# A change to a kernel

A Trainium2 kernel in raw Bass. Each change is traced through the code before it is run; then its result is given, and at the end why.

## The inputs

From the reference program:

~~~python
kernel_name = 'mk_xattn_seq_d2_seqx_r4_f3f353'
~~~

The reference program's inputs, by name, type and shape:

~~~text
x: float32 [8, 100, 512]
ctx_2048: float32 [8, 361, 512]
L0_xattn_w_q: float32 [512, 512]
L0_xattn_w_k: float32 [512, 512]
L0_xattn_w_v: float32 [512, 512]
L0_xattn_w_o: float32 [512, 512]
L0_xattn_alpha: float32 []
L1_xattn_ln1_scale: float32 [512]
L1_xattn_ln1_offset: float32 [512]
L1_xattn_wq1: float32 [512, 2048]
L1_xattn_bq1: float32 [2048]
L1_xattn_wk1: float32 [512, 2048]
L1_xattn_bk1: float32 [2048]
L1_xattn_wv1: float32 [512, 2048]
L1_xattn_bv1: float32 [2048]
L1_xattn_wo1: float32 [2048, 512]
L1_xattn_bo1: float32 [512]
L1_xattn_bias_k1: float32 [1, 1, 16, 128]
L1_xattn_bias_v1: float32 [1, 1, 16, 128]
L1_xattn_ln2_scale: float32 [512]
L1_xattn_ln2_offset: float32 [512]
L1_xattn_wq2: float32 [512, 2048]
L1_xattn_bq2: float32 [2048]
L1_xattn_wk2: float32 [512, 2048]
L1_xattn_bk2: float32 [2048]
L1_xattn_wv2: float32 [512, 2048]
L1_xattn_bv2: float32 [2048]
L1_xattn_wo2: float32 [2048, 512]
L1_xattn_bo2: float32 [512]
L1_xattn_bias_k2: float32 [1, 1, 16, 128]
L1_xattn_bias_v2: float32 [1, 1, 16, 128]
L1_xattn_ln_mlp_scale: float32 [512]
L1_xattn_ln_mlp_offset: float32 [512]
L1_xattn_w_fc1: float32 [512, 2048]
L1_xattn_b_fc1: float32 [2048]
L1_xattn_w_fc2: float32 [2048, 512]
L1_xattn_b_fc2: float32 [512]
~~~

## The kernel

This version passes the check below. Parts that the changes do not touch are left out, as marked.

~~~python
from contextlib import ExitStack
import numpy as np
import concourse.bass as bass
from concourse import mybir
F32 = mybir.dt.float32
F32R = mybir.dt.float32r
ACT = mybir.ActivationFunctionType
ALU = mybir.AluOpType
AX_X = mybir.AxisListType.X
P = 128
B, L, D = 8, 100, 512
S = 361
T = S + 1
H = 16
DC = D // P
HALVES = 2
TURNS = HALVES
NB = B // HALVES
N = NB * L
NQ = N // 2
CH = 121
CHUNKS = [(0, CH), (CH, CH), (2 * CH, T - 2 * CH)]
LAYERS = 2
FB = 16
# ... lines 25 to 35 left out
PT_STEP = BLK + 1
# ... lines 37 to 39 left out
PIECES = {
    "start": "q0 q1 k0 q2 k1 k2",
# ... lines 42 to 56 left out
ORDER = [piece for place in PLACES for piece in pieces(place)]
W_AT = {piece: i for i, piece in enumerate(ORDER)}
OUTPUTS = {"q": 1, "k": DC, "v": 1, "o": DC}
R_AT = {piece: sum(OUTPUTS[kind] for kind, _ in ORDER[:i]) for i, piece in enumerate(ORDER)}
R_LAYER = sum(OUTPUTS[kind] for kind, _ in ORDER)
W_LAYER = len(ORDER)
WBUFS = 4
# ... lines 64 to 85 left out
def made_in_order():
    def products(place):
        return [("y", R_AT[piece] + m) for piece in pieces(place) for m in range(OUTPUTS[piece[0]])]
    def attended(k, b):
        return [("u", U_AT[k, b] + part) for part in range(PARTS[k])]
    order, before = products("start"), []
    for k, b in STEPS:
        order += products((k, b, "a")) + products((k, b, "m")) + before + products((k, b, "b"))
        before = attended(k, b)
# ... lines 95 to 99 left out
def build(nc, xT_d, ctxT_d, ctx_d, l0w_d, alpha_d, head_w_d, cols_d, rows_d, norm_d, mlp_w_d, mlp_b_d, out_d):
    s0_d = nc.dram_tensor("s0_scratch", (H * N,), F32).ap()
    diff_d = nc.dram_tensor("diff_scratch", (LAYERS * H, P), F32).ap()
    dv_d = nc.dram_tensor("dv_scratch", (2, LAYERS * H * P), F32).ap()
    with ExitStack() as ctx:
# ... lines 105 to 119 left out
        mlp_b = sb("mlp_b", [P, FB])
        k_dot = sb("k_dot", [P, LAYERS * H])
        s0_bias = sb("s0_bias", [H, LAYERS])
        w0_hi, w0_lo = split("w0", [P, DC, LAYERS * H])
        s0_cols = sb("s0_cols", [P, len(BLOCKS), NB])
        xT = sb("xT", [P, DC, N])
        h_hi, h_lo = split("h", [P, DC, N])
# ... lines 127 to 133 left out
        with ExitStack() as norm:
            sb("before_norm", [P, DC * RING], F32, norm)
            cen = sb("cen", [P, 2, DC, NQ], F32, norm)
            with ExitStack() as squares:
                sq = sb("sq", [P, 2, DC, NQ], F32, squares)
            y_out = sb("y_out", [P, DC, N], F32, norm)
        with ExitStack() as single:
            q2_hi, q2_lo = split("q2", [P, DC, N], single)
            with ExitStack() as before_batches:
                l0w = [sb(f"l0w{j}", [P, DC, D], F32, before_batches) for j in range(4)]
            with ExitStack() as batches:
                x1 = sb("x1", [P, DC, N], F32, batches)
                x1_hi, x1_lo = split("x1", [P, DC, N], batches)
# ... lines 147 to 151 left out
            with ExitStack() as after_queries:
                x0_out = sb("x0_out", [P, DC, N], F32, after_queries)
# ... lines 154 to 161 left out
        with ExitStack() as mlp:
            x_next = sb("x_next", [P, DC, N], F32, mlp)
            sb("before_norm_too", [P, DC * (RING - N)], F32, mlp)
            sb("norm_space", [P, 2 * 9 * NQ], F32, mlp)
            sb("before_g", [P, 2 * N], F32, mlp)
            g_hi, g_lo = split("g", [P, 2, N], mlp)
            mlp_stage2 = sb("mlp_stage2", [P, 2, D], F32, mlp)
            sb("before_w1", [P, NB * RING - 2 * D], F32, mlp)
            w1_hi, w1_lo = split("w1", [P, 2, D], mlp)
# ... lines 171 to 175 left out
        with ExitStack() as layer_start:
            s0_rows = sb("s0_rows", [H, N], F32, layer_start)
# ... lines 178 to 184 left out
        aside_hi, aside_lo = split("aside", [P, N])
# ... lines 186 to 189 left out
        w_hi, w_lo = zip(*[split(f"wbuf{j}", [P, D]) for j in range(WBUFS)])
        stage = [sb(f"stage{j}", [P, D]) for j in range(STAGES)]
        w0 = sb("w0", [P, DC, LAYERS * H])
        psum = ctx.enter_context(nc.psum_tensor("psum", [P, 8, 512], F32))
        bank = [psum[:, j, :] for j in range(8)]
        S_BANK, PT_BANK, M_BANK = 0, 2, 3
# ... lines 196 to 213 left out
        norm_ld, n_mean, n_cen, n_sq, n_var, n_sd, n_rstd, n_scaled, n_hi, n_lo = sems(
            "norm_ld n_mean n_cen n_sq n_var n_sd n_rstd n_scaled n_hi n_lo")
        stage_ld = [sem(f"stage_ld{j}") for j in range(STAGES)]
        w_hi_s, stage_free = sems("w_hi_s stage_free")
        s0_mm, s0_row, s0_out, s0_ld = sems("s0_mm s0_row s0_out s0_ld")
        dv_hi_s, dv_lo_s, dv_out = sems("dv_hi_s dv_lo_s dv_out")
        dv_ld = [sem(f"dv_ld{j}") for j in range(2)]
        y_mm, y_hi, y_done = sems("y_mm y_hi y_done")
# ... lines 222 to 224 left out
        w1_hi_s, w2_hi_s, w1_ready, w2_ready = sems("w1_hi_s w2_hi_s w1_ready w2_ready")
        g_mm, g_gelu, g_hi_s, g_lo_s, m_mm, m_add = sems("g_mm g_gelu g_hi_s g_lo_s m_mm m_add")
# ... lines 227 to 230 left out
        def chunk(ap, c):
            return ap[:, c * P:(c + 1) * P]
        def attended(turn):
            return ((h_hi, h_lo), (x1_hi, x1_lo))[turn]
        def piece(n):
            return slice(n * NQ, (n + 1) * NQ)
        def batch(b):
            return slice(b * L, (b + 1) * L)
        def slot(h):
            return slice(h % SLOTS * L, (h % SLOTS + 1) * L)
        def columns(ap):
            return ap.rearrange("p (b q) -> p b q", q=L)
        def made_queries(h):
            if h in ASIDE:
                return columns(aside_hi[:, :]), columns(aside_lo[:, :])
            return a_hi[:, DC - 1, :, slot(h)], a_lo[:, DC - 1, :, slot(h)]
        def ring(f, rows):
            return slice(f % RING, f % RING + rows)
        def ring_parts(k):
            f0, f1 = BLOCKS[UNITS[k][0]][0], sum(BLOCKS[UNITS[k][-1]])
            turn = min(f1, (f0 // RING + 1) * RING)
            return [(0, turn - f0, ring(f0, turn - f0))] + [(turn - f0, f1 - f0, ring(turn, f1 - turn))] * (f1 > turn)
        def pt_columns(k, x):
            f0, rows = BLOCKS[UNITS[k][x]]
            start = f0 - BLOCKS[UNITS[k][0]][0]
            return slice(start, start + rows)
        def later_out(j, turn, m):
            n = (0, DC, 2 * DC)[j + turn] + m
            return n, bank[1 + n % 3][:, 0:N]
        def norm_at(half, l):
            return half * (LAYERS + 1) + l
        BETWEEN = norm_at(1, 0)
# ... lines 263 to 269 stand in the diff
            return j * 2 + n + 1
        def n_chunks(j, n, c):
            return (j * 2 + n) * DC + c + 1
        def mlp_out(m):
            return bank[(2, 3, 4, 7)[m]][:, 0:N]
        block = ctx.enter_context(nc.Block())
        @block.sync
        def _(sp):
            def load_ctx_columns(use, b):
                sp.dma_start(c_in[:, :, b * T:(b + 1) * T], ctxT_d[use % TURNS * NB + b]).then_inc(ct_ld[b], 16)
            def load_ctx_rows(use, b):
                rows = ctx_d[use % TURNS * NB + b].rearrange("(t p) d -> p t d", p=CH)
                sp.dma_start(r_in[0:CH, 3 * b:3 * b + 3, :], rows).then_inc(cr_ld[b], 16)
            def load_stage(use, src):
                sp.dma_start(stage[use % STAGES][:, :], src).then_inc(stage_ld[use % STAGES], 16)
            def load_key_weights(i):
                if i < KEYS_BEFORE:
                    wait(sp, kw_sum, i - KEYS + 1)
                    sp.dma_start(kb[i % KEYS][:, :], diff_d[i].partition_broadcast(P)).then_inc(kb_ld[i % KEYS], 16)
                    sp.dma_start(key_stage[i % KEYS][:, :], head_w_d[i * 4 + KINDS.index("q")])\
                      .then_inc(kb_ld[i % KEYS], 16)
                else:
                    sp.wait_ge(kw_sum, i)
                    sp.dma_start(kb_late[:, :], diff_d[i].partition_broadcast(P)).then_inc(late_ld, 16)
                    sp.dma_start(key_stage_late[:, :], head_w_d[i * 4 + KINDS.index("q")]).then_inc(late_ld, 16)
            def load_weights(ph, i):
# ... lines 296 to 341 left out
            def load_bias_rows(ph, pair):
                if pair >= 2:
                    sp.wait_ge(y_mm, ph * R_LAYER + R_AT["v", 2 * pair - 3] + 1)
                elif ph > 0:
                    sp.wait_ge(y_mm, ph * R_LAYER)
# ... lines 347 to 353 left out
            for half in range(HALVES):
                for l in range(LAYERS):
# ... lines 356 to 362 left out
                    sp.dma_start(s0_d.rearrange("(h n) -> h n", n=N), s0_rows[:, :]).then_inc(s0_out, 16)
# ... lines 364 to 366 left out
                    rows1 = s0_d[whole * BLK * NB:H * N].rearrange("(p b) -> p b", b=NB)
# ... lines 368 to 379 left out
                for fb in range(FB):
# ... lines 381 to 384 left out
                    elif fb == 2:
                        sp.wait_ge(y_mm, (ph + 1) * R_LAYER)
                        if half + 1 < HALVES:
                            sp.dma_start(x_next[:, :, :], out_d[1]).then_inc(xn_ld, 16)
                    elif fb >= 4:
                        sp.wait_ge(w2_ready, half * FB + fb - 3)
# ... lines 391 to 396 left out
                for m in range(DC):
                    sp.wait_ge(m_add, half * FB * DC + (DC * (FB - 1) + m + 1))
# ... lines 399 to 401 left out
        def _(pool):
# ... lines 403 to 427 left out
            def split_weights(ph, i):
                use = ph * W_LAYER + i
                held = stage[use % STAGES][:, :]
                hi, lo = w_hi[i % WBUFS][:, :], w_lo[i % WBUFS][:, :]
                pool.wait_ge(stage_ld[use % STAGES], use // STAGES * 16 + 16)
                if i >= WBUFS:
                    user = ORDER[i - WBUFS]
                    pool.wait_ge(y_mm, ph * R_LAYER + R_AT[user] + OUTPUTS[user[0]])
                elif ph > 0:
                    user = ORDER[W_LAYER - WBUFS + i]
                    pool.wait_ge(y_mm, (ph - 1) * R_LAYER + R_AT[user] + OUTPUTS[user[0]])
                copy(hi, held).then_inc(w_hi_s, 1)
                pool.wait_ge(w_hi_s, ph * W_LAYER + i + 1)
                nc.gpsimd.tensor_tensor(lo, held, hi.bitcast(F32), ALU.subtract).then_inc(stage_free, 1)
# ... lines 442 to 446 left out
            for half in range(HALVES):
                for l in range(LAYERS):
                    ph = half * LAYERS + l
                    for i in range(W_LAYER):
                        if norm_at(half, l) == BETWEEN and i == STAGES:
                            pool.wait_ge(n_lo, n_chunks(BETWEEN, 0, DC - 1))
# ... lines 453 to 459 left out
                            nc.gpsimd.memset(pb3[:, :, :].bitcast(F32), 0.0).then_inc(rows_clear, 1)
                        split_weights(ph, i)
                pool.wait_ge(y_mm, ph * R_LAYER + R_AT["v", H - 1] + 1)
                def w1_low(k):
                    pool.wait_ge(w1_hi_s, half * FB + k + 1)
                    nc.gpsimd.tensor_tensor(w1_lo[:, k % 2, :], mlp_stage[k % 4][:, 0, :],
                                            w1_hi[:, k % 2, :].bitcast(F32), ALU.subtract).then_inc(w1_ready, 1)
                def w2_low(k):
                    pool.wait_ge(w2_hi_s, half * FB + k + 1)
                    nc.gpsimd.tensor_tensor(w2_lo[:, k % 2, :], mlp_stage[k % 4][:, 1, :],
                                            w2_hi[:, k % 2, :].bitcast(F32), ALU.subtract).then_inc(w2_ready, 1)
                again = half + 1 < HALVES
                w1_low(0)
                w2_low(0)
                w1_low(1)
                for fb in range(FB):
                    if fb + 2 < FB:
                        w1_low(fb + 2)
                    if fb + 1 < FB:
                        w2_low(fb + 1)
                    if again and fb in CTX_ROWS_AT:
                        ctx_rows_lo(TURNS, CTX_ROWS_AT.index(fb))
        @block.tensor
        def _(pe):
            def mm3(out, a_h, a_l, x_hi, x_lo, start=True, stop=True):
# ... lines 485 to 499 stand in the diff
                return mm
            def key_bias():
                pe.wait_ge(kdot_done, 1)
                pe.wait_ge(lu_copied, TURNS * NB)
                for l in range(LAYERS):
                    mm = pe.matmul(bank[7][0:H, l:l + 1], k_dot[:, l * H:(l + 1) * H], mean_w[:, 0:1])
                mm.then_inc(b0_mm, 1)
            def single_head():
                def weights(j, c):
                    pe.wait_ge(l0w_ld[j * DC + c], 32)
                    for g in range(DC):
                        mm = pe.matmul(bank[j * DC + g], chunk(l0w[2 * j][:, c, :], g), l0w[2 * j + 1][:, c, :],
                                       start=(c == 0), stop=(c == DC - 1))
                        if c == DC - 1:
                            mm.then_inc(lw_mm, 1)
                def queries0():
                    pe.wait_ge(x_lo_s, 1)
                    pe.wait_ge(lw_lo, DC)
                    for m in range(DC):
                        product(bank[m][:, 0:N], lambda c: chunk(qk_hi[:, c, :], m), lambda c: chunk(qk_lo[:, c, :], m),
                                lambda c: h_hi[:, c, :], lambda c: h_lo[:, c, :]).then_inc(lq_mm, 1)
                def queries1(m):
                    n, out = later_out(0, 0, m)
                    pe.wait_ge(x_lo_s, 2)
                    wait(pe, lr_done, n - 2)
                    product(out, lambda c: chunk(qk_hi[:, c, :], m), lambda c: chunk(qk_lo[:, c, :], m),
                            lambda c: x1_hi[:, c, :], lambda c: x1_lo[:, c, :]).then_inc(lr_mm, 1)
                def outputs(turn, m):
# ... lines 528 to 531 left out
                    product(out, lambda c: chunk(vo_hi[:, c, :], m), lambda c: chunk(vo_lo[:, c, :], m),
                            lambda c: u_hi[:, c, :], lambda c: u_lo[:, c, :]).then_inc(lr_mm, 1)
                def scores0(g):
# ... lines 535 to 542 left out
                    product(bank[4 + g % 2][0:L, 0:T], lambda c: q2_hi[:, c, batch(b)], lambda c: q2_lo[:, c, batch(b)],
                            lambda c: c_hi[:, c, ctx_b], lambda c: c_lo[:, c, ctx_b]).then_inc(ls_mm, 1)
                def turn_probs0(g):
# ... lines 546 to 549 left out
                    for t, (t0, rows) in enumerate(CHUNKS):
                        mm = pe.transpose(bank[6][0:rows, t * L:(t + 1) * L], prob0[0:L, g % 2, t0:t0 + rows], ident[0:L, 0:L])
                    mm.then_inc(lp_mm, 1)
                def attend0(g):
# ... lines 554 to 559 left out
                    for t, (_, rows) in enumerate(CHUNKS):
                        mm = mm3(bank[7][0:L, :], p0_hi[0:rows, g % 2, t, :], p0_lo[0:rows, g % 2, t, :],
                                 r_hi[0:rows, 3 * b + t, :], r_lo[0:rows, 3 * b + t, :], start=(t == 0), stop=(t == 2))
                    mm.then_inc(lu_mm, 1)
                def turned(g):
                    pe.wait_ge(lu_copied, g + 1)
                    wait(pe, lu_lo, g)
                    for m in range(DC):
                        mm = pe.transpose(bank[0][:, m * L:(m + 1) * L], chunk(u_rows[0:L, g % 2, :], m), ident[0:L, 0:L])
                    mm.then_inc(lt_mm, 1)
                for c in range(DC):
                    weights(0, c)
                for c in range(DC - 1):
                    weights(1, c)
                queries0()
                weights(1, DC - 1)
# ... lines 576 to 621 left out
            def mean_sums(j, x, added):
                for c in range(DC):
                    added(c)
                    for n in range(2):
                        mm = pe.matmul(mean_of(j, n), mean_w[:, :], x[:, c, piece(n)], start=(c == 0), stop=(c == DC - 1))
                        if c == DC - 1:
                            mm.then_inc(n_mean, 1)
            def keep_busy(count, out=bank[4]):
                for _ in range(count):
                    pe.matmul(out[:, 0:P], mean_w[:, :], mean_w[:, :], start=True, stop=True)
            def square_sums(j):
                if j == BETWEEN:
                    pe.wait_ge(n_cen, n_chunks(j, 1, DC - 1))
                else:
                    keep_busy(BUSY_AT_CENTRE)
                for n in range(2):
                    for c in range(DC):
                        pe.wait_ge(n_sq, n_chunks(j, n, c))
                        mm = pe.matmul(var_of(j, n), mean_w[:, :], sq[:, n, c, :], start=(c == 0), stop=(c == DC - 1))
                    mm.then_inc(n_var, 1)
            def layer(half, l):
                ph = half * LAYERS + l
                j = norm_at(half, l)
                if j != BETWEEN:
                    if ph == 0:
                        mean_sums(j, xT, lambda c: pe.wait_ge(lr_done, 2 * DC + max(c, 1) + 1))
                    else:
                        mean_sums(j, xT, lambda c: pe.wait_ge(y_done, (ph - 1) * R_LAYER + R_AT["o", H - 1] + c + 1))
                    square_sums(j)
                    keep_busy(BUSY_AT_ROOTS)
                def free_bank(kind, n):
                    at = M_AT[kind, n] - MBUFS
                    if at >= 0:
                        user, before = MADE[at]
                        if user == "y":
                            pe.wait_ge(y_done, ph * R_LAYER + before + 1)
                        else:
                            pe.wait_ge(u_lo, ph * U_LAYER + before + 1)
                    return made_bank(kind, n)
                def output(kind, h, m=0):
                    return free_bank("y", R_AT[kind, h] + m)[:, 0:N]
                def weights(kind, h):
# ... lines 664 to 682 stand in the diff
                            lambda c: h_hi[:, c, :], lambda c: h_lo[:, c, :]).then_inc(y_mm, 1)
                def through_keys(h):
                    hi, lo = weights("k", h)
                    pe.wait_ge(y_done, ph * R_LAYER + R_AT["q", h] + 1)
                    q_hi, q_lo = made_queries(h)
                    for m in range(DC):
                        mm3(output("k", h, m), chunk(hi, m), chunk(lo, m), q_hi, q_lo).then_inc(y_mm, 1)
                def values(h):
                    k = UNIT_OF[h]
                    last = ph * U_LAYER + U_AT[k, NB - 1]
                    pe.wait_ge(pb_hi, ph * len(STEPS) + STEPS.index((k, NB - 1)) + 1)
                    pe.wait_ge(pb_lo, ph * len(STEPS) + STEPS.index((k, NB - 1)) + 1)
                    hi, lo = weights("v", h)
                    out = output("v", h)
                    for c in range(DC):
                        if c % (DC // PARTS[k]) == 0:
                            pe.wait_ge(u_lo, last + c * PARTS[k] // DC + 1)
                        mm3(out, chunk(hi, c), chunk(lo, c), a_hi[:, c, :, slot(h)], a_lo[:, c, :, slot(h)],
                            start=(c == 0), stop=False)
                    pe.wait_ge(dv_ld[h // 2 % 2], (ph * (H // 4) + h // 4 + 1) * 48)
                    pe.matmul(out, dv3[:, h // 2 % 2, h % 2 * P:(h % 2 + 1) * P], pb3[:, :, slot(h)], start=False, stop=True)\
                        .then_inc(y_mm, 1)
                def project(h):
                    hi, lo = weights("o", h)
                    pe.wait_ge(y_done, ph * R_LAYER + R_AT["v", h] + 1)
                    for m in range(DC):
                        mm3(output("o", h, m), chunk(hi, m), chunk(lo, m), a_hi[:, 0, :, slot(h)], a_lo[:, 0, :, slot(h)])\
                            .then_inc(y_mm, 1)
# ... lines 711 to 713 left out
                def scores(k, b, x):
# ... lines 715 to 720 left out
                    product(bank[S_BANK + i % 2][0:rows, 0:T], lambda c: a_hi[:, c, b, ring(f0, rows)],
                            lambda c: a_lo[:, c, b, ring(f0, rows)], lambda c: c_hi[:, c, ctx_b],
                            lambda c: c_lo[:, c, ctx_b]).then_inc(s_mm, 1)
                def turn_probs(k, b, x):
                    i = S_AT[k, b, x]
                    rows = BLOCKS[UNITS[k][x]][1]
                    pe.wait_ge(s_norm, ph * S_LAYER + i + 1)
                    turn = ph * S_LAYER + T_AT[k, b, x]
                    if T_AT[k, b, x] == 0:
                        pe.wait_ge(s0_row, ph + 1)
                    wait(pe, pt_lo, turn)
                    for t, (t0, t_rows) in enumerate(CHUNKS):
                        mm = pe.transpose(bank[PT_BANK][0:t_rows, t * PT_STEP:t * PT_STEP + rows],
                                          prob[0:rows, i % 2, t0:t0 + t_rows], ident[0:rows, 0:rows])
                    mm.then_inc(pt_mm, 1)
                def attend(k, b):
                    wide = BLOCKS[UNITS[k][-1]][0] + BLOCKS[UNITS[k][-1]][1] - BLOCKS[UNITS[k][0]][0]
                    pe.wait_ge(pt_lo, ph * S_LAYER + T_AT[k, b, len(UNITS[k]) - 1] + 1)
                    per = DC // PARTS[k]
                    for m in range(DC):
                        part = m // per
                        if m % per == 0:
                            held = free_bank("u", U_AT[k, b] + part)
                        out = held[:, m % per * wide:(m % per + 1) * wide]
                        for t, (_, rows) in enumerate(CHUNKS):
                            mm = mm3(out, chunk(r_hi[0:rows, 3 * b + t, :], m), chunk(r_lo[0:rows, 3 * b + t, :], m),
# ... lines 747 to 756 stand in the diff
                pe.wait_ge(ct_lo_s, (TURNS + 2 * half) * NB)
                pe.wait_ge(cr_lo_s, (TURNS + half) * NB)
                before = None
                for k, b in STEPS:
                    last = None if before is None else (*before, len(UNITS[before[0]]) - 1)
                    if k in LATE and b == 0:
                        scores(k, b, 0)
                        turn_probs(*last)
                        scores(k, b + 1, 0)
                        attend(*before)
                        turn_probs(k, b, 0)
                        run_pieces((k, b, "b"))
                        scores(k, b, 1)
                    elif k in LATE and b == 1:
                        run_pieces((k, b, "a"))
                        scores(k, b, 1)
                        turn_probs(*last)
                        run_pieces((k, b, "m"))
                        attend(*before)
                        turn_probs(k, b, 0)
                        run_pieces((k, b, "b"))
                    else:
                        scores(k, b, 0)
                        if before is not None:
                            turn_probs(*last)
                        run_pieces((k, b, "a"))
                        scores(k, b, 1)
                        if before is not None:
                            attend(*before)
                        turn_probs(k, b, 0)
                        run_pieces((k, b, "b"))
                        if len(UNITS[k]) == 3 and b == 0:
                            turn_probs(k, b, 1)
                            scores(k, b, 2)
                        elif len(UNITS[k]) == 3:
                            scores(k, b, 2)
                            turn_probs(k, b, 1)
                    before = k, b
                run_pieces("last turn")
                turn_probs(*before, len(UNITS[before[0]]) - 1)
                keep_busy(BUSY_AT_LAST_TURN, bank[S_BANK + S_LAYER % 2])
                attend(*before)
                run_pieces("end")
            def mlp_block(half):
                ph = half * LAYERS + LAYERS - 1
                j = norm_at(half, LAYERS)
                again = half + 1 < HALVES
                mean_sums(j, xT, lambda c: pe.wait_ge(y_done, ph * R_LAYER + R_AT["o", H - 1] + c + 1))
                square_sums(j)
                if again:
                    pe.wait_ge(xn_ld, 16)
# ... lines 808 to 828 stand in the diff
                    pe.wait_ge(w2_ready, half * FB + fb + 1)
                    pe.wait_ge(g_lo_s, half * FB + fb + 1)
                    for m in range(DC):
                        if fb > 0:
                            pe.wait_ge(m_add, (half * FB + fb - 1) * DC + m + 1)
                        mm3(mlp_out(m), chunk(w2_hi[:, fb % 2, :], m), chunk(w2_lo[:, fb % 2, :], m),
                            g_hi[:, fb % 2, :], g_lo[:, fb % 2, :]).then_inc(m_mm, 1)
                    if again and fb == SQUARES_AFTER:
                        square_sums(BETWEEN)
            single_head()
            for half in range(HALVES):
                for l in range(LAYERS):
                    layer(half, l)
                mlp_block(half)
        @block.scalar
        def _(act):
            def copy(out, in_):
                return nc.scalar.activation(out, in_, ACT.Copy)
            def ctx_columns_hi(use, b):
                ctx_b = slice(b * T, (b + 1) * T)
                act.wait_ge(ct_ld[b], use * 16 + 16)
                copy(c_hi[:, :, ctx_b], c_in[:, :, ctx_b]).then_inc(ct_hi_s, 1)
            def ctx_rows_hi(use, b):
                at = slice(3 * b, 3 * b + 3)
                act.wait_ge(cr_ld[b], use * 16 + 16)
                copy(r_hi[0:CH, at, :], r_in[0:CH, at, :]).then_inc(cr_hi_s, 1)
            def single_head():
# ... lines 856 to 859 left out
                def weights_hi(j):
                    for g in range(j * DC, j * DC + DC):
                        act.wait_ge(lw_mm, g + 1)
                        copy((qk_hi, vo_hi)[j][:, g % DC, :], bank[g]).then_inc(lw_hi, 1)
                def queries0_hi(m):
                    act.wait_ge(lq_mm, m + 1)
                    copy(q2_hi[:, m, :], bank[m][:, 0:N]).then_inc(lq_hi, 1)
# ... lines 867 to 870 left out
                def exp0(g):
# ... lines 872 to 874 left out
                    nc.scalar.activation(prob0[0:L, g % 2, 1:T], bank[4 + g % 2][0:L, 1:T], ACT.Exp, bias=st[:, 1:2],
                                         scale=FULL_SCALE, accum_out=st[:, 2:3]).then_inc(ls_exp, 1)
                def probs0_hi(g):
                    act.wait_ge(lp_mm, g + 1)
                    wait(act, lu_mm, g - 1)
                    copy(p0_hi[0:CH, g % 2, :, :].rearrange("p t q -> p (t q)"), bank[6][0:CH, 0:3 * L]).then_inc(lp_hi, 1)
                def rows_of(g):
# ... lines 882 to 884 left out
                    nc.scalar.activation(u_rows[0:L, g % 2, :], bank[7][0:L, :], ACT.Copy, scale=stats[0:L, g % 2, 3:4])\
                      .then_inc(lu_copied, 1)
                def turned_hi(g):
                    act.wait_ge(lt_mm, g + 1)
                    copy(attended(g // NB)[0][:, :, batch(g % NB)], bank[0][:, 0:DC * L].rearrange("p (m q) -> p m q", q=L))\
# ... lines 890 to 894 left out
                copy(h_hi[:, :, :], xT[:, :, :]).then_inc(x_hi_s, 1)
# ... lines 896 to 957 left out
            def norm_squares(j, n):
                for c in range(DC):
                    act.wait_ge(n_cen, n_chunks(j, n, c))
                    nc.scalar.activation(sq[:, n, c, :], cen[:, n, c, :], ACT.Square).then_inc(n_sq, 1)
            def norm_roots(j):
                for n in range(2):
                    act.wait_ge(n_var, n_pieces(j, n))
                    nc.scalar.activation(var_of(j, n), var_of(j, n), ACT.Sqrt, bias=eps_col[:, :]).then_inc(n_sd, 1)
            def norm_hi(j):
                for n in range(2):
                    for c in range(DC):
                        act.wait_ge(n_scaled, n_chunks(j, n, c))
                        nc.scalar.activation(h_hi[:, c, piece(n)], cen[:, n, c, :], ACT.Identity,
                                             bias=norm_p[:, j % (LAYERS + 1), c, OFFSET_COL:OFFSET_COL + 1]).then_inc(n_hi, 1)
            def layer(half, l):
                ph = half * LAYERS + l
                if ph == 0:
                    act.wait_ge(b0_mm, 1)
                    nc.scalar.activation(s0_bias[:, :], bank[7][0:H, 0:LAYERS], ACT.Copy, scale=HEAD_SCALE * D)\
                        .then_inc(b0_s, 1)
                if norm_at(half, l) != BETWEEN:
                    load_table(ACT.Sqrt)
                    norm_squares(norm_at(half, l), 0)
                    norm_squares(norm_at(half, l), 1)
                    norm_roots(norm_at(half, l))
# ... lines 983 to 989 stand in the diff
                                         bias=s0_bias[:, l:l + 1], scale=HEAD_SCALE).then_inc(s0_row, 1)
                def made(kind, h, m=0):
                    n = R_AT[kind, h] + m
                    act.wait_ge(y_mm, ph * R_LAYER + n + 1)
                    return columns(made_bank("y", n)[:, 0:N])
                def bias_of(kind, h):
                    return cols[:, kind, l * H + h:l * H + h + 1]
                def queries_hi(h):
                    if ph == 0 and h == ASIDE[0]:
                        act.wait_ge(kw_sum, LAYERS * H)
                    nc.scalar.activation(made_queries(h)[0], made("q", h), ACT.Identity, bias=bias_of(BQ, h))\
                        .then_inc(y_hi, 1)
                def through_keys_hi(h):
                    for m in range(DC):
                        nc.scalar.activation(a_hi[:, m, :, slot(h)], made("k", h, m), ACT.Copy, scale=HEAD_SCALE)\
                            .then_inc(y_hi, 1)
                def values_hi(h):
                    nc.scalar.activation(a_hi[:, 0, :, slot(h)], made("v", h), ACT.Identity, bias=bias_of(BV, h))\
                        .then_inc(y_hi, 1)
                def run_pieces(place, start=0):
                    for kind, h in pieces(place)[start:]:
                        if kind != "o":
                            {"q": queries_hi, "k": through_keys_hi, "v": values_hi}[kind](h)
                def exps(k, b, x):
                    i = S_AT[k, b, x]
# ... lines 1015 to 1021 left out
                    nc.scalar.activation(prob[0:rows, i % 2, :], bank[S_BANK + i % 2][0:rows, 0:T], ACT.Exp,
                                         bias=st[:, 0:1], accum_out=st[:, 2:3]).then_inc(s_exp, 1)
                def probs_hi(k, b, x):
# ... lines 1025 to 1027 left out
                    turned = bank[PT_BANK][0:CH, 0:3 * PT_STEP].rearrange("p (t q) -> p t q", q=PT_STEP)[:, :, 0:rows]
# ... lines 1029 to 1093 left out
            def mlp_block(half):
                def w1_high(k):
                    act.wait_ge(mstage_ld[k % 4], half * (FB // 4 * 16) + k // 4 * 16 + 16)
                    if k >= 2:
                        act.wait_ge(g_mm, half * FB + k - 1)
                    copy(w1_hi[:, k % 2, :], mlp_stage[k % 4][:, 0, :]).then_inc(w1_hi_s, 1)
                def w2_high(k):
                    act.wait_ge(mstage_ld[k % 4], half * (FB // 4 * 16) + k // 4 * 16 + 16)
                    if k >= 2:
                        act.wait_ge(m_mm, (half * FB + k - 1) * DC)
# ... lines 1104 to 1114 left out
                for fb in range(FB):
                    act.wait_ge(g_mm, half * FB + fb + 1)
                    nc.scalar.activation(bank[fb % 2][:, 0:N], bank[fb % 2][:, 0:N], ACT.Gelu, bias=mlp_b[:, fb:fb + 1])\
                      .then_inc(g_gelu, 1)
                    act.wait_ge(g_gelu, half * FB + fb + 1)
                    if fb >= 2:
                        act.wait_ge(m_mm, (half * FB + fb - 1) * DC)
                    copy(g_hi[:, fb % 2, :], bank[fb % 2][:, 0:N]).then_inc(g_hi_s, 1)
                    if fb + 2 < FB:
                        w1_high(fb + 2)
                    if fb + 1 < FB:
# ... lines 1126 to 1130 left out
                    if again and fb in SQUARED_AFTER:
                        norm_squares(BETWEEN, SQUARED_AFTER.index(fb))
                    if again and fb == ROOTS_AFTER:
                        norm_roots(BETWEEN)
                if again:
                    act.wait_ge(g_mm, (half + 1) * FB)
                    norm_hi(BETWEEN)
# ... lines 1138 to 1146 left out
        def _(dve):
            sub = ALU.subtract
            def low(out, value, hi):
                return nc.vector.tensor_tensor(out, value, hi.bitcast(F32), sub)
            def low_biased(out, value, bias, hi):
                return nc.vector.scalar_tensor_tensor(out=out, in0=value, scalar=bias, in1=hi.bitcast(F32), op0=ALU.add,
                                                      op1=sub)
            def low_scaled(out, value, scale, hi):
                return nc.vector.scalar_tensor_tensor(out=out, in0=value, scalar=scale, in1=hi.bitcast(F32), op0=ALU.mult,
# ... lines 1156 to 1160 left out
            def key_sums(i):
# ... lines 1162 to 1167 left out
                for c in range(DC):
                    summed = nc.vector.tensor_tensor_reduce(
                        out=chunk(held, c), in0=chunk(held, c), in1=diffs[:, :], scale=1.0, scalar=0.0, op0=ALU.mult,
# ... lines 1171 to 1176 left out
            def key_parts(l):
                at = slice(l * H, (l + 1) * H)
                dve.wait_ge(kw_sum, (l + 1) * H)
                nc.vector.tensor_copy(w0_hi[:, :, at], w0[:, :, at]).then_inc(w0_hi_s, 1)
                dve.wait_ge(w0_hi_s, l + 1)
                low(w0_lo[:, :, at], w0[:, :, at], w0_hi[:, :, at]).then_inc(w0_s, 1)
            def single_head():
                def weights_lo(j):
                    for g in range(j * DC, j * DC + DC):
                        dve.wait_ge(lw_hi, g + 1)
                        low((qk_lo, vo_lo)[j][:, g % DC, :], bank[g], (qk_hi, vo_hi)[j][:, g % DC, :]).then_inc(lw_lo, 1)
                def queries0_lo(m):
                    dve.wait_ge(lq_hi, m + 1)
                    low(q2_lo[:, m, :], bank[m][:, 0:N], q2_hi[:, m, :]).then_inc(lq_lo, 1)
# ... lines 1191 to 1194 left out
                def maxima0(g):
                    st = stats[0:L, g % 2, :]
                    dve.wait_ge(ls_mm, g + 1)
                    nc.vector.reduce_max(st[:, 0:1], bank[4 + g % 2][0:L, 1:T], AX_X).then_inc(ls_max, 1)
# ... lines 1199 to 1205 left out
                def probs0_lo(g):
                    dve.wait_ge(lp_hi, g + 1)
                    low(p0_lo[0:CH, g % 2, :, :].rearrange("p t q -> p (t q)"), bank[6][0:CH, 0:3 * L],
                        p0_hi[0:CH, g % 2, :, :].rearrange("p t q -> p (t q)")).then_inc(lp_lo, 1)
                def turned_lo(g):
                    u_hi, u_lo = attended(g // NB)
                    dve.wait_ge(lu_hi, g + 1)
                    low(u_lo[:, :, batch(g % NB)], bank[0][:, 0:DC * L].rearrange("p (m q) -> p m q", q=L),
# ... lines 1214 to 1221 left out
                low(h_lo[:, :, :], xT[:, :, :], h_hi[:, :, :]).then_inc(x_lo_s, 1)
# ... lines 1223 to 1295 left out
                    residual(1, m)
            def norm_centre(j, x, n):
                dve.wait_ge(n_mean, n_pieces(j, n))
                for c in range(DC):
                    nc.vector.tensor_tensor(cen[:, n, c, :], x[:, c, piece(n)], mean_of(j, n), sub).then_inc(n_cen, 1)
            def norm_invert(j, n):
                dve.wait_ge(n_sd, n_pieces(j, n))
                nc.vector.reciprocal(var_of(j, n), var_of(j, n)).then_inc(n_rstd, 1)
            def norm_scale(j, n):
                dve.wait_ge(n_rstd, n_pieces(j, n))
                for c in range(DC):
                    scale = norm_p[:, j % (LAYERS + 1), c, SCALE_COL:SCALE_COL + 1]
                    nc.vector.scalar_tensor_tensor(out=cen[:, n, c, :], in0=cen[:, n, c, :], scalar=scale, in1=var_of(j, n),
                                                   op0=ALU.mult, op1=ALU.mult).then_inc(n_scaled, 1)
            def norm_lo(j, n):
                for c in range(DC):
                    dve.wait_ge(n_hi, n_chunks(j, n, c))
                    low_biased(h_lo[:, c, piece(n)], cen[:, n, c, :],
                               norm_p[:, j % (LAYERS + 1), c, OFFSET_COL:OFFSET_COL + 1], h_hi[:, c, piece(n)])\
                        .then_inc(n_lo, 1)
            def norm_dve(j):
                norm_centre(j, xT, 0)
                norm_centre(j, xT, 1)
                if j == 0:
                    key_parts(0)
# ... lines 1321 to 1327 stand in the diff
                    return nc.vector.scalar_tensor_tensor(out=out, in0=value, scalar=bias, in1=x, op0=ALU.add, op1=ALU.add)
                return nc.vector.tensor_tensor(out, value, x, ALU.add)
            def layer(half, l):
                ph = half * LAYERS + l
                if norm_at(half, l) != BETWEEN:
                    norm_dve(norm_at(half, l))
                def made(kind, h, m=0):
                    n = R_AT[kind, h] + m
                    return columns(made_bank("y", n)[:, 0:N])
                def hi_made(kind, h, m=0):
                    at = W_AT[kind, h]
                    dve.wait_ge(y_hi, ph * (R_LAYER - H * DC) + sum(OUTPUTS[x] for x, _ in ORDER[:at] if x != "o") + m + 1)
                def bias_of(kind, h):
                    return cols[:, kind, l * H + h:l * H + h + 1]
                def queries_lo(h):
                    hi_made("q", h)
                    q_hi, q_lo = made_queries(h)
                    low_biased(q_lo, made("q", h), bias_of(BQ, h), q_hi).then_inc(y_done, 1)
                def through_keys_lo(h):
                    for m in range(DC):
                        hi_made("k", h, m)
                        low_scaled(a_lo[:, m, :, slot(h)], made("k", h, m), HEAD_SCALE, a_hi[:, m, :, slot(h)])\
                            .then_inc(y_done, 1)
                def values_lo(h):
                    hi_made("v", h)
                    low_biased(a_lo[:, 0, :, slot(h)], made("v", h), bias_of(BV, h), a_hi[:, 0, :, slot(h)])\
                        .then_inc(y_done, 1)
                def add_output(h):
                    for m in range(DC):
# ... lines 1357 to 1359 left out
                        dve.wait_ge(y_mm, n + 1)
# ... lines 1361 to 1364 left out
                def maxima(k, b, x):
# ... lines 1366 to 1369 left out
                    scored = bank[S_BANK + i % 2][0:rows, 0:T]
# ... lines 1371 to 1382 left out
                def probs_lo(k, b, x):
# ... lines 1384 to 1386 left out
                    turned = bank[PT_BANK][0:CH, 0:3 * PT_STEP].rearrange("p (t q) -> p t q", q=PT_STEP)[:, :, 0:rows]
# ... lines 1388 to 1466 left out
            def mlp_block(half):
# ... lines 1468 to 1474 left out
                def gate_lo(fb):
                    dve.wait_ge(g_hi_s, half * FB + fb + 1)
                    low(g_lo[:, fb % 2, :], bank[fb % 2][:, 0:N], g_hi[:, fb % 2, :]).then_inc(g_lo_s, 1)
                gate_lo(0)
                for fb in range(FB):
                    last = fb == FB - 1
                    if not last:
                        gate_lo(fb + 1)
                    for m in range(DC):
                        dve.wait_ge(m_mm, (half * FB + fb) * DC + m + 1)
# ... lines 1485 to 1487 left out
                    if again and fb in CENTRED_AFTER:
                        norm_centre(BETWEEN, x_next, CENTRED_AFTER.index(fb))
                    if again and fb == INVERTED_AFTER:
                        norm_invert(BETWEEN, 0)
                        norm_invert(BETWEEN, 1)
                    if again and fb == SCALED_AFTER:
                        norm_scale(BETWEEN, 0)
                        norm_scale(BETWEEN, 1)
                    if again and fb == FB - 2:
                        norm_lo(BETWEEN, 0)
                if again:
                    norm_lo(BETWEEN, 1)
                    dve.wait_ge(m_add, FB * DC)
# ... lines 1501 to 1511 left out
def kernel(**inputs):
# ... lines 1513 to 1527 left out
    x = a["x"].reshape(HALVES, N, D)[::-1]
# ... lines 1529 to 1531 left out
    arrays = {
# ... lines 1533 to 1544 left out
        "mlp_w": np.stack([head_cols(a["L1_xattn_w_fc1"]), a["L1_xattn_w_fc2"].reshape(FB, P, D)], 2),
        "mlp_b": a["L1_xattn_b_fc1"].reshape(FB, P).T,
# ... lines 1547 to 1552 left out
    out = nc.dram_tensor("out_dram", (HALVES, P, DC, N), F32, kind="ExternalOutput").ap()
# ... lines 1554 to 1556 left out
~~~

## The check

Each version is built for the chip and then run in the instruction-level simulator with its race detector on. The run must end, and the outputs must be finite and agree with the reference within bounds. A version can fail by a data race, a semaphore race, a deadlock, NaN or inf, wrong values, a read of memory that it has not written, or a refusal by the build. The simulator fills memory that was never written with NaN and refuses most reads of bytes that still belong to an earlier tile.

## Change 1, to the kernel above

~~~diff
--- before.py
+++ after.py
@@ -263,7 +263,7 @@
         def mean_of(j, n):
             return bank[5 + n if j == BETWEEN else n][:, 0:NQ]
         def var_of(j, n):
-            return bank[5 + n][:, NQ:N] if j == BETWEEN else bank[2 + n][:, 0:NQ]
+            return bank[5 + n][:, NQ:N] if j == BETWEEN else bank[3 + 4 * n][:, 0:NQ]
         def made_bank(kind, n):
             return bank[M_BANK + (M_AT[kind, n] + 2) % MBUFS]
         def n_pieces(j, n):
@@ -485,15 +485,19 @@
                 pe.matmul(out, a_h, x_hi, start=start, stop=False)
                 pe.matmul(out, a_h, x_lo, start=False, stop=False)
                 return pe.matmul(out, a_l, x_hi, start=False, stop=stop)
-            def product_of_norm(out, a_h, a_l, j, n):
-                for c in range(DC):
-                    pe.wait_ge(n_hi, n_chunks(j, n, c))
-                    pe.matmul(out, a_h(c), h_hi[:, c, piece(n)], start=(c == 0), stop=False)
-                    pe.matmul(out, a_l(c), h_hi[:, c, piece(n)], start=False, stop=False)
-                for c in range(DC):
-                    pe.wait_ge(n_lo, n_chunks(j, n, c))
-                    mm = pe.matmul(out, a_h(c), h_lo[:, c, piece(n)], start=False, stop=(c == DC - 1))
-                return mm
+            def products_of_norm(j, outs, highs, lows):
+                for n in range(2):
+                    for c in range(DC):
+                        pe.wait_ge(n_hi, n_chunks(j, n, c))
+                        for out, a_h, a_l in zip(outs, highs, lows):
+                            pe.matmul(out[:, piece(n)], a_h(c), h_hi[:, c, piece(n)], start=(n == c == 0), stop=False)
+                            pe.matmul(out[:, piece(n)], a_l(c), h_hi[:, c, piece(n)], start=False, stop=False)
+                for n in range(2):
+                    for c in range(DC):
+                        pe.wait_ge(n_lo, n_chunks(j, n, c))
+                        ends = [pe.matmul(out[:, piece(n)], a_h(c), h_lo[:, c, piece(n)], start=False,
+                                          stop=(n == 1 and c == DC - 1)) for out, a_h in zip(outs, highs)]
+                return ends
             def product(out, a_h, a_l, x_hi, x_lo):
                 for c in range(DC):
                     mm = mm3(out, a_h(c), a_l(c), x_hi(c), x_lo(c), start=(c == 0), stop=(c == DC - 1))
@@ -664,19 +668,20 @@
                     i = W_AT[kind, h]
                     pe.wait_ge(stage_free, ph * W_LAYER + i + 1)
                     return w_hi[i % WBUFS], w_lo[i % WBUFS]
-                def bias_scores(n):
+                def first_products():
                     if ph < LAYERS:
                         pe.wait_ge(w0_s, ph + 1)
                     if j == BETWEEN:
                         pe.wait_ge(m_add, (half * FB - 1) * DC + 1)
+                    (q0_hi, q0_lo), (q1_hi, q1_lo) = weights("q", 0), weights("q", 1)
                     first = slice(l * H, (l + 1) * H)
-                    product_of_norm(bank[PT_BANK][0:H, piece(n)], lambda c: w0_hi[:, c, first],
-                                    lambda c: w0_lo[:, c, first], j, n).then_inc(s0_mm, 1)
-                def first_queries(h, n):
-                    hi, lo = weights("q", h)
-                    done = product_of_norm(output("q", h)[:, piece(n)], lambda c: chunk(hi, c), lambda c: chunk(lo, c), j, n)
-                    if n == 1:
-                        done.then_inc(y_mm, 1)
+                    biased, q0, q1 = products_of_norm(
+                        j, (bank[PT_BANK][0:H, 0:N], output("q", 0), output("q", 1)),
+                        (lambda c: w0_hi[:, c, first], lambda c: chunk(q0_hi, c), lambda c: chunk(q1_hi, c)),
+                        (lambda c: w0_lo[:, c, first], lambda c: chunk(q0_lo, c), lambda c: chunk(q1_lo, c)))
+                    biased.then_inc(s0_mm, 1)
+                    q0.then_inc(y_mm, 1)
+                    q1.then_inc(y_mm, 1)
                 def queries(h):
                     hi, lo = weights("q", h)
                     product(output("q", h), lambda c: chunk(hi, c), lambda c: chunk(lo, c),
@@ -747,10 +752,7 @@
                                      pT_hi[0:rows, t, 0:wide], pT_lo[0:rows, t, 0:wide], start=(t == 0), stop=(t == 2))
                         if m % per == per - 1:
                             mm.then_inc(u_mm, 1)
-                for n in range(2):
-                    first_queries(0, n)
-                    bias_scores(n)
-                    first_queries(1, n)
+                first_products()
                 if j == BETWEEN:
                     pe.wait_ge(m_add, half * FB * DC)
                 run_pieces("start", 2)
@@ -808,21 +810,20 @@
                     mean_sums(BETWEEN, x_next, lambda c: None)
                 else:
                     keep_busy(BUSY_AT_ROOTS)
-                def first_hidden(fb, n):
-                    pe.wait_ge(w1_ready, half * FB + fb + 1)
-                    done = product_of_norm(bank[fb % 2][:, piece(n)], lambda c: chunk(w1_hi[:, fb % 2, :], c),
-                                           lambda c: chunk(w1_lo[:, fb % 2, :], c), j, n)
-                    if n == 1:
-                        done.then_inc(g_mm, 1)
+                def first_hidden():
+                    pe.wait_ge(w1_ready, half * FB + 2)
+                    g0, g1 = products_of_norm(
+                        j, (bank[0], bank[1]), (lambda c: chunk(w1_hi[:, 0, :], c), lambda c: chunk(w1_hi[:, 1, :], c)),
+                        (lambda c: chunk(w1_lo[:, 0, :], c), lambda c: chunk(w1_lo[:, 1, :], c)))
+                    g0.then_inc(g_mm, 1)
+                    g1.then_inc(g_mm, 1)
                 def hidden(fb):
                     pe.wait_ge(w1_ready, half * FB + fb + 1)
                     pe.wait_ge(g_lo_s, half * FB + fb - 1)
                     product(bank[fb % 2][:, 0:N], lambda c: chunk(w1_hi[:, fb % 2, :], c),
                             lambda c: chunk(w1_lo[:, fb % 2, :], c), lambda c: h_hi[:, c, :], lambda c: h_lo[:, c, :])\
                         .then_inc(g_mm, 1)
-                for n in range(2):
-                    for fb in range(2):
-                        first_hidden(fb, n)
+                first_hidden()
                 for fb in range(FB):
                     if 0 < fb < FB - 1:
                         hidden(fb + 1)
@@ -983,7 +984,7 @@
                     norm_hi(norm_at(half, l))
                     load_table(ACT.Exp)
                 def bias_row():
-                    act.wait_ge(s0_mm, ph * 2 + 2)
+                    act.wait_ge(s0_mm, ph + 1)
                     act.wait_ge(b0_s, 1)
                     nc.scalar.activation(s0_rows[:, :].rearrange("h (q b) -> h b q", b=NB),
                                          bank[PT_BANK][0:H, 0:N].rearrange("h (b q) -> h b q", q=L), ACT.Identity,
@@ -1321,7 +1322,8 @@
                 for n in range(2):
                     norm_invert(j, n)
                     norm_scale(j, n)
-                    norm_lo(j, n)
+                norm_lo(j, 0)
+                norm_lo(j, 1)
             def add(out, value, x, l, m, first):
                 if first:
                     bias = norm_p[:, l, m, RES_COL:RES_COL + 1]
~~~

### Trace

1. The hunks in diff order.
   - `var_of` outside BETWEEN moves from banks 2 and 3 to banks 3 and 7.
   - `product_of_norm` (one output, one half of the columns) becomes `products_of_norm` (several outputs, both halves), with start only at `n == c == 0` and stop only at the end.
   - `bias_scores` and `first_queries` become `first_products`. It writes banks 2, 5 and 6, increments `s0_mm` once per layer, and increments `y_mm` for q0 and then q1.
   - The call site follows that change.
   - `first_hidden` writes banks 0 and 1 together, waits for `w1_ready` at `half * FB + 2`, and increments `g_mm` twice.
   - `bias_row` waits for `s0_mm` at `ph + 1`.
   - `norm_dve` runs invert and scale for both halves first, then `norm_lo` for both.

2. Accumulation flags. N = 400, NQ = 200, and one bank holds 512 fp32. For each output the first matmul (n=0, c=0, `a_h`) has start=True on columns 0:200. Every matmul on 200:400 has start=False. Does the second half add onto stale data? The Trainium skill's PSUM page says a starting matmul clears the written-bits of the whole 2 KiB bank over the quadrants that it writes. Columns 200:400 therefore have clear bits, and the first matmul of n=1 (`a_h(0)`) overwrites while the rest add. The three outputs lie in different banks, so no start clears another's bits. The bias output covers 16 partitions, so quadrant 0 is cleared and only quadrant 0 is used. Each half receives hi·hi, lo·hi and hi·lo for 4 chunks, the same terms as before. The stop flag has no effect on the data.

3. Banks of q0 and q1. `made_bank` gives `M_BANK + (M_AT + 2) % MBUFS`. The order starts with `products("start")`, so q0 is 0 and q1 is 1, giving banks 5 and 6. Slot 2 (k0) is bank 7 if MBUFS is 5. That constant is left out, and 8 banks allow no more than 5. The bias uses bank 2.

4. Can the early start on bank 2 meet a reader? Outputs now begin at `n_hi(0,0)`, while `norm_scale(j, 0)` may still read `var_of(j, 0)` for c=1..3. With the old bank 2 that would collide. `3 + 4 * n` puts the variances in 3 and 7, apart from 2, 5, 6 and also from 0 and 1, which the MLP uses.

5. Who held bank 7 before the square sums at j=0? `key_bias` writes `bank[7][0:H, l:l + 1]`, and ScalarE reads it into `s0_bias` at the head of layer(0,0), before `norm_squares`. The PE writes bank 7 in `square_sums` at n=1, after `pe.wait_ge(n_sq, n_chunks(j, n, c))`, which is at least 5. Those increments come from ScalarE instructions behind the `s0_bias` read, and the PSUM page calls that queue strict FIFO. The call to `key_bias` is in left-out lines. It must precede, since ScalarE waits for `b0_mm` before any square. The earlier `attend0` use of bank 7 is closed by `pe.wait_ge(lu_copied, TURNS * NB)`.

6. Bank 7 and bank 3 at j=1, 2, 4 and 5 were made banks. `mean_sums` waits for `y_done` up to `R_AT["o", H - 1] + 4`, so the "o" outputs and those before them on VectorE have been consumed. The "u" results were waited for in `values` through `u_lo`. At j=0, bank 3 was a `later_out` bank; the mean wait reaches `lr_done` = 2·4+3+1 = 12, all of them.

7. When are banks 3 and 7 rewritten after the norm? k0's first product comes in `run_pieces("start", 2)`, after `products_of_norm` waited for `n_lo(1, 3)`. VectorE issues that after both `norm_scale` calls. In the MLP, `mlp_out` uses 2, 3, 4 and 7, but only after `g_lo_s`, which follows `g_mm` and so the same `n_lo` waits. Meanwhile `keep_busy` writes bank 4 and the BETWEEN mean uses 5 and 6. Sqrt on bank 7 beside reciprocal on bank 3 touches different banks.

8. BETWEEN (j=3, ph=2). Means and variances sit in banks 5 and 6, just where q0 and q1 go, and q1 on bank 6 formerly started after `n_lo(0,3)`. Is bank 6 still read by `norm_scale(BETWEEN, 1)`? Before any product the PE now waits for `m_add` at (16−1)·4+1 = 61, the first add of fb=15. VectorE issues that after `norm_lo(BETWEEN, 0)` at fb=14, whose `cen` input requires the scale work, and `SCALED_AFTER` scales both halves together. So banks 5 and 6 are free, and bank 2, `mlp_out(0)`, has been read by that same add.

9. Does that earlier `m_add` wait deadlock? At fb=14 VectorE needs `n_hi(BETWEEN, 0, c)`. ScalarE supplies it after `g_mm` 16, which `hidden(15)` gave. The PE's fb=15 products need `g_lo_s` 16, issued by `gate_lo(15)` ahead of `norm_lo`. So `m_mm` 61 and `m_add` 61 arrive without the new products. `norm_lo(BETWEEN, 1)` follows and needs only `n_hi`.

10. New DVE order: invert 0, scale 0, invert 1, scale 1, lo 0, lo 1. `norm_invert(1)` needs `n_sd` for n=1, which ScalarE gives in `norm_roots` before `norm_hi`; the PE's second square sum precedes the new products. Nothing in that chain waits for `n_lo`. The PE waits for all `n_hi` before any `n_lo`: the same production order, no cycle. Counts run j·8+1 to j·8+8, unchanged.

11. `weights("q", 0)` and `weights("q", 1)` are now both waited for first. Their splits are i=0 and 1; for ph>0 they need `y_mm` of the previous layer only. Four weight buffers keep both live, and i=4 waits for q0's `y_mm`. `w0_s` was already needed before q0's `y_mm` increment.

12. `s0_mm`: one increment per layer, so ph=0 gives 1 and ph=3 gives 4, matching `ph + 1`. `y_mm`: q0 increments, then q1, each on its own last matmul, and matmuls complete in program order. `g_mm` 1 means that bank 0 is finished and 2 that bank 1 is, as `ends` issues in that order.

13. `first_hidden` on banks 0 and 1 starts at `n_hi(0,0)`. Are the means in 0 and 1 still read? `square_sums` waited for every `n_sq(1, c)`, each behind `n_cen(1, c)`, so both centres are done. `w1_ready` at `half*FB+2` was already needed before the first `g_mm`, which ScalarE's loop awaits, so no new cycle arises. `w1_hi[:, 0]` is not rewritten until `g_mm` reaches 1.

14. Weighing. No fault was met. The riskiest new access is q1 writing bank 6 at BETWEEN, closed by `pe.wait_ge(m_add, (half * FB - 1) * DC + 1)`; next is the bank 7 variance, closed by the `n_sq` and `y_done` waits. The clear bits on the second half close the arithmetic. The forecast is a pass; left-out lines are the remaining uncertainty.

Verdict before the run: it passes the check (chance of passing: 88 in 100).

### Result

The version passed the check. It also gave the right result on a Trainium2 chip.

## Why change 1 passed

A near version failed with a data race:

~~~text
PsumBankConflict: PSUM bank conflict (core 0): PE WRITE(psum) and the earlier DVE READ(psum) both use PSUM bank 2, partitions 0-31, and nothing orders them: the earlier instruction is DVE instruction #260 and engine PE is only synchronized with DVE instructions through #257.
[cut]
~~~

From that version to this one:

~~~diff
--- before.py
+++ after.py
@@ -264,5 +264,5 @@
             return bank[5 + n if j == BETWEEN else n][:, 0:NQ]
         def var_of(j, n):
-            return bank[5 + n][:, NQ:N] if j == BETWEEN else bank[2 + n][:, 0:NQ]
+            return bank[5 + n][:, NQ:N] if j == BETWEEN else bank[3 + 4 * n][:, 0:NQ]
         def made_bank(kind, n):
             return bank[M_BANK + (M_AT[kind, n] + 2) % MBUFS]
@@ -491,11 +491,11 @@
                         pe.wait_ge(n_hi, n_chunks(j, n, c))
                         for out, a_h, a_l in zip(outs, highs, lows):
-                            pe.matmul(out[:, piece(n)], a_h(c), h_hi[:, c, piece(n)], start=(c == 0), stop=False)
+                            pe.matmul(out[:, piece(n)], a_h(c), h_hi[:, c, piece(n)], start=(n == c == 0), stop=False)
                             pe.matmul(out[:, piece(n)], a_l(c), h_hi[:, c, piece(n)], start=False, stop=False)
                 for n in range(2):
                     for c in range(DC):
                         pe.wait_ge(n_lo, n_chunks(j, n, c))
-                        ends = [pe.matmul(out[:, piece(n)], a_h(c), h_lo[:, c, piece(n)], start=False, stop=(c == DC - 1))
-                                for out, a_h in zip(outs, highs)]
+                        ends = [pe.matmul(out[:, piece(n)], a_h(c), h_lo[:, c, piece(n)], start=False,
+                                          stop=(n == 1 and c == DC - 1)) for out, a_h in zip(outs, highs)]
                 return ends
             def product(out, a_h, a_l, x_hi, x_lo):
~~~

The PSUM page decides this: two engines must not use one bank and 32-partition quadrant at the same time, so semaphores must order them. In `first_products` the bias score is the first output. Outside BETWEEN, the only wait ahead of its matmul into `bank[PT_BANK][0:H, 0:N]`, bank 2, that covers any of this norm's scales is `pe.wait_ge(n_hi, n_chunks(j, n, c))`. With n=0, c=0 that `n_hi` follows one `n_scaled` increment. VectorE may then still run `norm_scale(j, 0)` for c=1 to 3, each reading `var_of(j, 0)`.

In the near version that variance lay in `bank[2 + n]`, bank 2. Its message names a PE write and a DVE read of bank 2, partitions 0-31, with PE synchronized through DVE #257 and the read at #260. The gap of three matches c=0 to c=3, so the pair is likely the first bias matmul and the last scale; the message names no source line.

`bank[3 + 4 * n]` moves the variances to banks 3 and 7, which none of the three early outputs uses.

The kernel before this change also held the variance in bank 2. There `first_queries(0, n)` ran ahead of `bias_scores(n)`, and its wait for `n_lo` up to c=3 put every scale of that half before the bias matmul. A chip run of the near version: not run.

The trace in hindsight. The forecast was right. Step 4 decided it: it saw that `norm_scale` may still read c=1 to 3 when the early matmul starts, and that "With the old bank 2 that would collide", which the near version's message bears out. Step 3 rested on the left-out `MBUFS` and `M_AT`, step 5 inferred an unseen call of `key_bias`, and step 8 leaned on the unprinted `SCALED_AFTER`. The pass settles these doubts for the simulator run, and the chip gave the right result. Step 14 ranked bank 6 at BETWEEN first and bank 7 next, rather than the bank 2 overlap already found in step 4.

To carry over. When matmuls are reordered to start on the first ready chunk, list which PSUM banks VectorE still reads for the later chunks, and check that no early output uses one of them unless a wait covers the last read.
